# A change to a kernel

A Trainium2 kernel in raw Bass. Each change is traced through the code before it is run; then its result is given, and at the end why.

## The inputs

The reference program's inputs, by name, type and shape:

~~~text
x: float32 [32, 112, 512]
ctx_2048: float32 [32, 375, 512]
mask_Bx1xSxS2_ff0: float32 [32, 1, 112, 375]
L0_xattn_Wq: float32 [512, 512]
L0_xattn_bq: float32 [512]
L0_xattn_Wk: float32 [512, 128]
L0_xattn_bk: float32 [128]
L0_xattn_Wv: float32 [512, 128]
L0_xattn_bv: float32 [128]
L0_xattn_Wo: float32 [512, 512]
L0_xattn_bo: float32 [512]
L0_xattn_gamma: float32 [512]
L0_xattn_beta: float32 [512]
L1_xattn_Wq: float32 [512, 512]
L1_xattn_bq: float32 [512]
L1_xattn_Wk: float32 [512, 128]
L1_xattn_bk: float32 [128]
L1_xattn_Wv: float32 [512, 128]
L1_xattn_bv: float32 [128]
L1_xattn_Wo: float32 [512, 512]
L1_xattn_bo: float32 [512]
L1_xattn_gamma: float32 [512]
L1_xattn_beta: float32 [512]
~~~

## The kernel

This version passes the check below. Parts that the changes do not touch are left out, as marked.

~~~python
import concourse.bass as bass
from concourse import mybir
from contextlib import ExitStack
F32 = mybir.dt.float32
BF16 = mybir.dt.bfloat16
U32 = mybir.dt.uint32
I32 = mybir.dt.int32
ALU = mybir.AluOpType
ACT = mybir.ActivationFunctionType
AX_X = mybir.AxisListType.X
B, S, S2, D = 32, 112, 375, 512
NH, NKV, HD = 32, 8, 16
NG = NH // NKV
LAYERS = 2
P = 128
DC = D // P
KC = 3
KCS = S2 // KC
GL = NG * S
SCALE = float(HD) ** -0.5
EPS = 1e-6
LOWEST = -3.0e38
TERMS = [(0, 0), (0, 1), (1, 0), (1, 1), (0, 2), (2, 0)]
NT = len(TERMS)
KT = NT * HD
PARTS = 3
KM = KT + PARTS
PIECES = 12
HALF = PIECES // 2
NPV = PIECES // 2
RING = 4
HEADS_AT = [0, 0, 3, 3, 3, 3, 4, 3, 3, 3, 3, 4]
HEAD0 = [sum(HEADS_AT[:k]) for k in range(PIECES + 1)]
HH = NH // 2
NSTACK = 2 * NT
assert KCS * KC == S2 and HEAD0[-1] == NH and KM <= P and HEAD0[7] == HH
def units(L, i):
    main = i if L == 0 else i - 1
    ahead = i - 1 if L == 0 else i + 1
    post = ahead - 1
    proj = main + 1
    return main, ahead, post, proj
def exists(L, i):
    if i is None:
        return True, True, True, True
    return tuple(0 <= b < B for b in units(L, i))
def need(eng, sem, value):
    if isinstance(value, int) and value <= 0:
        return
    eng.wait_ge(sem, value)
def piece(k):
    half, chunk, pair = k // HALF, (k % HALF) // 2, k % 2
    return chunk, [4 * half + 2 * pair + j for j in range(2)]
def cross_attention_two_layers(nc, xT_d, x_d, ctxT_d, mask_d, mflat_d, W, out):
    with ExitStack() as ctx:
        def sb(name, shape, dt=F32):
            return ctx.enter_context(nc.sbuf_tensor(name, shape, dt))
        def ps(name, shape, dt=F32):
            return ctx.enter_context(nc.psum_tensor(name, shape, dt))
        def sem(name):
            return ctx.enter_context(nc.semaphore(name))
        def per_layer(make, name, *a):
            return [make(f"{name}{L}", *a) for L in range(LAYERS)]
# ... lines 64 to 69 left out
        bk = per_layer(sb, "bk", [P, 1])
        bv = per_layer(sb, "bv", [KCS, P])
        bo = per_layer(sb, "bo", [S, D])
        gamma = per_layer(sb, "gamma", [S, D])
        beta = per_layer(sb, "beta", [S, D])
        ident = sb("ident", [P, P])
        ident4 = sb("ident4", [S, NG, S])
        identb = sb("identb", [S, S], BF16)
        neghalf = sb("neghalf", [S, 1])
        pause = sb("pause", [S, 1])
        mflat = sb("mflat", [P, B * S * S2 // P], U32)
        mcol = sb("mcol", [P, 1])
        mrow = sb("mrow", [1, 2])
        mflag = sb("mflag", [1, 1], I32)
        ctxT = per_layer(sb, "ctxT", [P, DC, S2])
        xT = per_layer(sb, "xT", [P, DC, S])
        xin = sb("xin", [S, D])
        mask = per_layer(sb, "mask", [S, S2])
        qf = sb("qf", [P, GL])
        qr = sb("qr", [P, GL])
        qp = sb("qp", [P, PARTS, GL], BF16)
        kf = sb("kf", [P, S2])
        kr = sb("kr", [P, S2])
        kp = sb("kp", [P, PARTS, S2], BF16)
        qs = per_layer(sb, "qs", [P, NKV, GL], BF16)
        ks = per_layer(sb, "ks", [P, NKV, S2], BF16)
        vs = per_layer(sb, "vs", [KCS, KC, NKV, HD, 2])
        scratch = sb("scratch", [S, S2])
        mx = per_layer(sb, "mx", [S, NH])
        mr = sb("mr", [S, HH])
        mp = sb("mp", [S, 2 * PARTS, HH], BF16)
        mT = sb("mT", [PARTS * HH, S], BF16)
        probs = sb("probs", [KCS, RING, 2, GL])
        oraw = [sb(f"oraw{h}", [P, GL]) for h in range(2)]
        oc = sb("oc", [P, GL])
        osum = sb("osum", [P, GL])
        orec = sb("orec", [P, GL])
        on = sb("on", [P, GL])
        res = per_layer(sb, "res", [S, D])
        tsum = sb("tsum", [S, D])
        stats = sb("stats", [S, 6])
        mv = sb("mv", [S, 2])
# ... lines 112 to 119 left out
        job = ps("job", [P, 512])
        jobb = job[:, :].bitcast(BF16)
        w_in = sem("w_in")
        mf_in = sem("mf_in")
# ... lines 124 to 126 left out
        flag_col = sem("flag_col")
        flag_row = sem("flag_row")
        flag_ok = sem("flag_ok")
        ctx_in = per_layer(sem, "ctx_in")
# ... lines 131 to 133 left out
        k_ps = per_layer(sem, "k_ps")
        v_ps = per_layer(sem, "v_ps")
        q_ps = per_layer(sem, "q_ps")
        o_ps = per_layer(sem, "o_ps")
        t_ps = sem("t_ps")
        mt_ps = per_layer(sem, "mt_ps")
        k_evac = per_layer(sem, "k_evac")
# ... lines 141 to 149 left out
        v_ready = per_layer(sem, "v_ready")
# ... lines 151 to 162 left out
        o_in = per_layer(sem, "o_in")
        o_rec = per_layer(sem, "o_rec")
        on_ready = per_layer(sem, "on_ready")
        res_ready = per_layer(sem, "res_ready")
        o_evac = per_layer(sem, "o_evac")
# ... lines 168 to 173 left out
        NW = 10 * LAYERS
        block = ctx.enter_context(nc.Block())
        @block.sync
        def _(sp):
            def load_ctx(L, b):
                sp.dma_start(ctxT[L][:, :, :].rearrange("p a b -> p (a b)"), ctxT_d[b]).then_inc(ctx_in[L], 16)
            def load_mask(L, b):
                sp.dma_start(mask[L][:, :], mask_d[b]).then_inc(mask_in[L], 16)
            def load_xT(b):
                sp.dma_start(xT[0][:, :, :].rearrange("p a b -> p (a b)"), xT_d[b]).then_inc(xT_in, 16)
            def load_x(b):
                sp.dma_start(xin[:, :], x_d[b]).then_inc(x_in, 16)
            def stack_terms(L, h, dst, src, which):
                for t, parts in enumerate(TERMS):
                    sp.dma_start(dst[HD * t:HD * t + HD, 4 * h:4 * h + 4, :].rearrange("d g n -> d (g n)"),
                                 src[64 * h:64 * h + 64, parts[which], :]).then_inc(stack[L][h], 16)
            def max_rows(L, h, count):
                need(sp, mt_evac[L], count)
                sp.dma_start(qs[L][KT:KM, 4 * h:4 * h + 4, :].rearrange("p g n -> p (g n)"), mT[:, :])\
                  .then_inc(m_rows[L][h], 16)
            def outputs(L, h, count):
                need(sp, pv_evac[L][h], count)
                for dst, r0 in ((oc, 0), (osum, 1)):
                    sp.dma_start(dst[64 * h:64 * h + 64, :], oraw[h][r0::2, :]).then_inc(o_in[L], 16)
            def slot(L, i, has):
                main, ahead, post, proj = units(L, i)
                m_ok, a_ok, p_ok, j_ok = has
                O = 1 - L
                def count(value):
                    return value if isinstance(value, int) else sp.snap(value)
# ... lines 204 to 207 left out
                scores_half, scores_all = count(PIECES * main + HALF), count(PIECES * main + PIECES)
                if L == 0 and j_ok:
                    need(sp, q_ps[0], projs)
                    load_xT(projs)
                if L == 0 and m_ok:
                    need(sp, res_ready[0], mains)
                    load_x(mains)
                if p_ok:
                    outputs(O, 1, aheads)
                if m_ok:
                    max_rows(L, 1, main_half2)
                if a_ok and not (isinstance(ahead, int) and ahead + 1 >= B):
                    need(sp, v_ps[O], aheads1)
                    load_ctx(O, aheads1)
                if j_ok:
                    need(sp, k_p3[L], projs1)
                    need(sp, sc_ps[L], scores_half)
                    stack_terms(L, 0, ks[L], kp, 1)
                if m_ok:
                    if p_ok:
                        need(sp, on_ready[O], aheads)
                    outputs(L, 0, projs)
                if p_ok and O == 1:
                    need(sp, y_ready[1], aheads)
                    sp.dma_start(out[post], y[1][:, :]).then_inc(out_done, 16)
                if a_ok:
                    max_rows(O, 0, ahead_half1)
                if j_ok:
                    need(sp, sc_ps[L], scores_all)
                    load_mask(L, projs)
# ... lines 238 to 241 left out
            def load_rows(L):
                for dst, key in ((bv, "bv"), (bo, "bo"), (gamma, "gamma"), (beta, "beta")):
                    n = dst[L].shape[0]
                    sp.dma_start(dst[L][:, :], W[L][key].to_broadcast([n, dst[L].shape[1]])).then_inc(w_in, 16)
            for L in range(LAYERS):
                sp.dma_start(wk[L][:, :, :].rearrange("p a b -> p (a b)"), W[L]["Wk"]).then_inc(w_in, 16)
                load_ctx(L, 0)
                sp.dma_start(wq[L][:, :, :, :].rearrange("p a b c -> p (a b c)"), W[L]["Wq"]).then_inc(w_in, 16)
                sp.dma_start(wv[L][:, :, :].rearrange("p a b -> p (a b)"), W[L]["Wv"]).then_inc(w_in, 16)
                sp.dma_start(wo[L][:, :, :].rearrange("p a b -> p (a b)"), W[L]["Wo"]).then_inc(w_in, 16)
                sp.dma_start(bq[L][:, :], W[L]["bq"]).then_inc(w_in, 16)
                sp.dma_start(bk[L][:, :], W[L]["bk"]).then_inc(w_in, 16)
                load_rows(L)
            sp.dma_start(mflat[:, :], mflat_d).then_inc(mf_in, 16)
            sp.wait_ge(consts, 1)
            run(sp, slot)
            sp.wait_ge(out_done, 16 * B)
        @block.gpsimd
        def _(pool):
            nc.gpsimd.memset(ident[:, :], 0.0).then_inc(ids, 1)
            nc.gpsimd.memset(ident4[:, :, :], 0.0).then_inc(ids, 1)
            nc.gpsimd.memset(neghalf[:, :], -0.5).then_inc(ids, 1)
            pool.wait_ge(ids, 3)
            nc.gpsimd.affine_select(out=ident[:, :], in_=ident[:, :], compare_op=ALU.not_equal, fill=1.0,
                                    base=0, pattern=[[-1, P]], channel_multiplier=1).then_inc(idd, 1)
            nc.gpsimd.affine_select(out=ident4[:, :, :], in_=ident4[:, :, :], compare_op=ALU.not_equal, fill=1.0,
                                    base=0, pattern=[[0, NG], [-1, S]], channel_multiplier=1).then_inc(idd, 1)
            def slot(L, i, has):
                main, ahead, post, proj = units(L, i)
                m_ok, a_ok, p_ok, j_ok = has
                O = 1 - L
                if p_ok and O == 0:
                    need(pool, x_in, 16 * (post + 1))
                    need(pool, o_evac[0], post)
                    nc.gpsimd.tensor_tensor(res[0][:, :], xin[:, :], bo[0][:, :], ALU.add).then_inc(res_ready[0], 1)
                if j_ok:
                    need(pool, k_p1[L], proj + 1)
# ... lines 279 to 281 left out
                if p_ok:
# ... lines 283 to 289 left out
                    else:
                        need(pool, t_ps, post)
                        need(pool, res_ready[1], post)
                    nc.gpsimd.tensor_tensor(y[O][:, :], zg[:, :], beta[O][:, :], ALU.add).then_inc(y_ready[O], 1)
                if a_ok and O == 1:
                    need(pool, y_ready[0], ahead + 1)
                    need(pool, o_evac[1], ahead)
                    nc.gpsimd.tensor_tensor(res[1][:, :], y[0][:, :], bo[1][:, :], ALU.add).then_inc(res_ready[1], 1)
                if j_ok:
                    need(pool, q_p1[L], proj + 1)
# ... lines 300 to 305 left out
        def _(act):
            def slot(L, i, has):
                main, ahead, post, proj = units(L, i)
                m_ok, a_ok, p_ok, j_ok = has
                O = 1 - L
                def exp(k):
                    if not m_ok:
                        return
                    need(act, sc_ps[L], PIECES * main + k + 1)
                    if k >= RING:
                        need(act, pv_ps[L], NPV * main + (k - RING) // 2 + 1)
                    elif p_ok:
                        need(act, pv_ps[O], NPV * post + (PIECES - RING + k) // 2 + 1)
                    nc.scalar.activation(probs[:, k % RING, :, :], sc[k % 2][0:KCS, :, 0:GL], ACT.Exp)\
                      .then_inc(exp_done[L], 1)
                def pv_out(U, h, b, before):
                    need(act, pv_ps[U], NPV * b + 3 * (h + 1))
                    if before is not None:
                        need(act, o_in[before[0]], 64 * before[1] + 32 * (h + 1))
                    nc.scalar.copy(oraw[h][:, :], pv[:, 0:GL]).then_inc(pv_evac[U][h], 1)
                def m_out(U, h, b, rows):
                    need(act, mt_ps[U], 2 * b + h + 1)
                    if rows is not None:
                        need(act, m_rows[rows[0]][1 - h], 16 * rows[1])
                    nc.scalar.copy(mT[:, :], jobb[0:PARTS * HH, 0:S]).then_inc(mt_evac[U], 1)
                for k in range(PIECES):
                    exp(k)
                    if k == 1 and p_ok:
                        first, last = isinstance(main, int) and main < 1, isinstance(main, int) and main > B
                        pv_out(O, 1, post, (O, post - 1) if last else None if first else (L, main - 1))
                    if k == 2 and m_ok:
                        m_out(L, 1, main, (L, main + 1))
                    if k == 4 and j_ok:
                        need(act, k_ps[L], proj + 1)
                        if a_ok:
                            need(act, k_r[O], ahead + 1)
                            need(act, stack[O][0], 16 * NSTACK * (ahead + 1))
                            need(act, stack[O][1], 16 * NSTACK * (ahead + 1))
                        nc.scalar.activation(kf[:, :], job[:, 0:S2], ACT.Identity, bias=bk[L][:, 0:1])\
                          .then_inc(k_evac[L], 1)
                        need(act, k_evac[L], proj + 1)
                        nc.scalar.copy(kp[:, 0, :], kf[:, :]).then_inc(k_p1[L], 1)
                    if k == 5 and j_ok:
                        need(act, k_r[L], proj + 1)
                        nc.scalar.copy(kp[:, 1, :], kr[:, :]).then_inc(k_p2[L], 1)
                    if k == 7 and m_ok:
                        pv_out(L, 0, main, (O, post) if p_ok else None)
                    if k == 8 and a_ok:
                        m_out(O, 0, ahead, (L, main + 1) if m_ok else None)
                    if k == 9 and p_ok and O == 0:
                        need(act, t_ps, post + 1)
                        need(act, q_ps[1], post)
                        nc.scalar.copy(xT[1][:, :, :].rearrange("p a b -> p (a b)"), job[:, 0:GL])\
                          .then_inc(xT_ready, 1)
                    if k == 10 and j_ok:
# ... lines 361 to 375 left out
        def _(dve):
            for L in range(LAYERS):
                nc.vector.memset(qs[L][:, :, :].bitcast(U32), 0)
                nc.vector.memset(ks[L][:, :, :], 1.0)
                nc.vector.memset(vs[L][:, :, :, :, 1], 1.0)
            last = nc.vector.memset(mp[:, :, :], 0.0)
            last.then_inc(consts, 1)
            dve.wait_ge(w_in, 16 * NW)
            for L in range(LAYERS):
                nc.vector.tensor_scalar(bqs[L][:, :], bq[L][:, :], SCALE, None, ALU.mult).then_inc(consts, 1)
            dve.wait_ge(idd, 2)
            nc.vector.tensor_copy(identb[:, :], ident[0:S, 0:S]).then_inc(idd, 1)
            dve.wait_ge(mf_in, 16)
            nc.vector.tensor_reduce(mcol[:, :], mflat[:, :], AX_X, ALU.max).then_inc(flag_col, 1)
            dve.wait_ge(flag_row, 1)
            nc.vector.tensor_reduce(mrow[:, 0:1], job[0:1, 0:P], AX_X, ALU.max).then_inc(flag_ok, 1)
            dve.wait_ge(flag_ok, 1)
            nc.vector.tensor_scalar(mflag[:, :], mrow[:, 0:1], 0.0, None, ALU.is_gt).then_inc(flag_ok, 1)
            def slots(masked):
                def slot(L, i, has):
                    main, ahead, post, proj = units(L, i)
                    m_ok, a_ok, p_ok, j_ok = has
                    O = 1 - L
                    def maximum(hh):
                        need(dve, ms_ps[O], NH * ahead + hh + 1)
                        if masked:
                            nc.vector.tensor_tensor(scratch[:, :], ms[hh % 2][0:S, 0:S2], mask[O][:, :], ALU.add)\
                              .then_inc(m_masked[O], 1)
                            need(dve, m_masked[O], NH * ahead + hh + 1)
                            nc.vector.tensor_reduce(mx[O][:, hh:hh + 1], scratch[:, :], AX_X, ALU.max)\
                              .then_inc(max_done[O], 1)
                            need(dve, max_done[O], NH * ahead + hh + 1)
                        else:
                            nc.vector.tensor_reduce(mx[O][:, hh:hh + 1], ms[hh % 2][0:S, 0:S2], AX_X, ALU.max)\
                              .then_inc(max_done[O], 1)
                    def max_parts(U, h, b):
                        cols = mx[U][:, HH * h:HH * h + HH]
                        done = 4 * (2 * b + h)
                        need(dve, max_done[U], NH * b + HH * (h + 1))
                        if h == 1:
                            need(dve, mt_ps[U], 2 * b + 1)
                        elif m_ok:
                            need(dve, mt_ps[L], 2 * main + 2)
                        nc.vector.tensor_scalar(mp[:, 0, :], cols, -1.0, None, ALU.mult).then_inc(m_part[U], 1)
                        need(dve, m_part[U], done + 1)
                        nc.vector.scalar_tensor_tensor(out=mr[:, :], in0=cols, scalar=-1.0, in1=mp[:, 0, :],
                                                       op0=ALU.mult, op1=ALU.subtract).then_inc(m_part[U], 1)
                        need(dve, m_part[U], done + 2)
                        nc.vector.tensor_copy(mp[:, 1, :], mr[:, :]).then_inc(m_part[U], 1)
                        need(dve, m_part[U], done + 3)
                        nc.vector.tensor_tensor(mp[:, 2, :], mr[:, :], mp[:, 1, :], ALU.subtract)\
                          .then_inc(m_part[U], 1)
                    if m_ok:
                        max_parts(L, 1, main)
                    for k in range(PIECES):
                        if k == 3 and a_ok:
                            need(dve, v_ps[O], ahead + 1)
                            if p_ok:
                                need(dve, pv_ps[O], NPV * (post + 1))
                            nc.vector.tensor_tensor(
                                vs[O][:, :, :, :, 0], job[0:KCS, 0:KC * P].rearrange("p (c g d) -> p c g d", c=KC, d=HD),
                                bv[O][:, :].rearrange("p (g d) -> p g d", d=HD).unsqueeze(1)
                                .to_broadcast([KCS, KC, NKV, HD]), ALU.add).then_inc(v_ready[O], 1)
                        if a_ok:
                            if k == 2:
                                need(dve, mask_in[O], 16 * (ahead + 1))
                            for hh in range(HEAD0[k], HEAD0[k + 1]):
                                maximum(hh)
                        if k in (3, 4) and p_ok:
                            c0 = (k - 3) * GL // 2
                            if k == 3:
                                need(dve, o_in[O], 64 * (post + 1))
                            nc.vector.reciprocal(orec[:, c0:c0 + GL // 2], osum[:, c0:c0 + GL // 2])\
                              .then_inc(o_rec[O], 1)
                        if k == 4 and p_ok:
                            need(dve, o_rec[O], 2 * (post + 1))
                            nc.vector.tensor_tensor(on[:, :], oc[:, :], orec[:, :], ALU.mult)\
                              .then_inc(on_ready[O], 1)
                        if k == 6 and p_ok:
                            need(dve, o_ps[O], post + 1)
                            need(dve, res_ready[O], post + 1)
                            nc.vector.tensor_tensor(tsum[:, :], job[0:S, 0:D], res[O][:, :], ALU.add)\
                              .then_inc(o_evac[O], 1)
                            need(dve, o_evac[O], post + 1)
                            nc.vector.bn_stats(stats[:, :], tsum[:, :]).then_inc(ln[O], 1)
                            need(dve, ln[O], 3 * post + 1)
                            nc.vector.memset(pause[:, :], 0.0)
                            nc.vector.bn_aggr(mv[:, :], stats[:, :]).then_inc(ln[O], 1)
                            need(dve, ln[O], 3 * post + 2)
                            nc.vector.tensor_scalar(veps[:, :], mv[:, 1:2], EPS, None, ALU.add).then_inc(ln[O], 1)
                        if k == 7:
                            if a_ok:
                                max_parts(O, 0, ahead)
                            if p_ok:
                                need(dve, rs_ready[O], post + 1)
                                nc.vector.tensor_scalar(z[:, :], tsum[:, :], mv[:, 0:1], rstd[:, 0:1], ALU.subtract,
                                                        ALU.mult).then_inc(z_ready[O], 1)
                return slot
            dve.wait_ge(flag_ok, 2)
            any_mask = dve.value_load(mflag[0:1, 0:1], min_val=0, max_val=1)
            with dve.If(any_mask == 0):
# ... lines 477 to 480 left out
        def _(pe):
            def slots(masked):
                def slot(L, i, has):
                    main, ahead, post, proj = units(L, i)
                    m_ok, a_ok, p_ok, j_ok = has
                    O = 1 - L
                    job_free = [(q_evac[O], NG * (ahead + 1)) if a_ok else (mt_evac[L], 2 * main + 1) if m_ok else None]
                    def take_job_bank():
                        if job_free[0] is not None:
                            need(pe, *job_free[0])
                    def scores(k):
                        chunk, groups = piece(k)
                        if k == 0 or k == HALF:
                            need(pe, m_rows[L][k // HALF], 16 * (main + 1))
                        if k >= 2:
                            need(pe, exp_done[L], PIECES * main + k - 1)
                        elif p_ok:
                            need(pe, exp_done[O], PIECES * post + PIECES - 1 + k)
                        rows = slice(KCS * chunk, KCS * chunk + KCS)
                        for j, g in enumerate(groups):
                            last = nc.tensor.matmul(sc[k % 2][0:KCS, j, 0:GL], ks[L][0:KM, g, rows], qs[L][0:KM, g, :],
                                                    start=True, stop=not masked)
                            if masked:
                                last = nc.tensor.matmul(sc[k % 2][0:KCS, j, 0:GL], mask[L][:, rows],
                                                        ident4[:, :, :].rearrange("p c l -> p (c l)"),
                                                        start=False, stop=True)
                        last.then_inc(sc_ps[L], 1)
                    def maximum(hh):
                        if hh % HH == 0:
                            need(pe, stack[O][hh // HH], 16 * NSTACK * (ahead + 1))
                        if hh >= 2:
                            need(pe, max_done[O], NH * ahead + hh - 1)
                        elif m_ok:
                            need(pe, max_done[L], NH * main + NH - 1 + hh)
                        g, c = hh // NG, hh % NG
                        nc.tensor.matmul(ms[hh % 2][0:S, 0:S2], qs[O][0:KT, g, S * c:S * c + S], ks[O][0:KT, g, :],
                                         start=True, stop=True).then_inc(ms_ps[O], 1)
                    def values(U, q, b, before):
                        half, chunk = q // KC, q % KC
                        need(pe, exp_done[U], PIECES * b + 2 * q + 2)
                        if q == 0:
                            need(pe, v_ready[U], b + 1)
                            if before is not None:
                                need(pe, pv_evac[before[0]][1], before[1] + 1)
                        if q == KC:
                            need(pe, pv_evac[U][0], b + 1)
                        for j in range(4):
                            last = nc.tensor.matmul(pv[32 * j:32 * j + 32, 0:GL], vs[U][:, chunk, 4 * half + j, :, :].rearrange("s d two -> s (d two)"),
                                                    probs[:, (2 * q + j // 2) % RING, j % 2, :],
                                                    start=(chunk == 0), stop=(chunk == KC - 1))
                        last.then_inc(pv_ps[U], 1)
                    def max_columns(U, h, b):
                        take_job_bank()
                        need(pe, m_part[U], 4 * (2 * b + h + 1))
                        nc.tensor.transpose(jobb[0:2 * PARTS * HH, 0:S], mp[:, :, :].rearrange("p a b -> p (a b)"),
                                            identb[:, :]).then_inc(mt_ps[U], 1)
                        job_free[0] = (mt_evac[U], 2 * b + h + 1)
                    def project_values():
                        take_job_bank()
                        need(pe, ctx_in[O], 16 * (ahead + 1))
                        for c in range(KC):
                            for t in range(DC):
                                last = nc.tensor.matmul(job[0:KCS, P * c:P * c + P], ctxT[O][:, t, KCS * c:KCS * c + KCS],
                                                        wv[O][:, t, :], start=(t == 0), stop=(t == DC - 1))
                        last.then_inc(v_ps[O], 1)
                        job_free[0] = (v_ready[O], ahead + 1)
                    def project_keys():
                        take_job_bank()
                        need(pe, ctx_in[L], 16 * (proj + 1))
                        for t in range(DC):
                            last = nc.tensor.matmul(job[:, 0:S2], wk[L][:, t, :], ctxT[L][:, t, :],
                                                    start=(t == 0), stop=(t == DC - 1))
                        last.then_inc(k_ps[L], 1)
                        job_free[0] = (k_evac[L], proj + 1)
                    def project_outputs():
                        take_job_bank()
                        need(pe, on_ready[O], post + 1)
                        for c in range(NG):
                            last = nc.tensor.matmul(job[0:S, 0:D], on[:, S * c:S * c + S], wo[O][:, c, :],
                                                    start=(c == 0), stop=(c == NG - 1))
                        last.then_inc(o_ps[O], 1)
                        job_free[0] = (o_evac[O], post + 1)
                    def transpose_rows():
                        take_job_bank()
                        need(pe, y_ready[0], post + 1)
                        for t in range(DC):
                            last = nc.tensor.transpose(job[:, S * t:S * t + S], y[0][:, P * t:P * t + P], ident[0:S, 0:S])
                        last.then_inc(t_ps, 1)
                        job_free[0] = (xT_ready, post + 1)
                    def project_queries(c0):
                        if c0 == 0:
                            take_job_bank()
                            if L == 0:
                                need(pe, xT_in, 16 * (proj + 1))
                            else:
                                need(pe, xT_ready, proj + 1)
                        for c in (c0, c0 + 1):
                            for t in range(DC):
                                last = nc.tensor.matmul(job[:, S * c:S * c + S], wq[L][:, t, c, :], xT[L][:, t, :],
                                                        start=(t == 0), stop=(t == DC - 1))
                        if c0:
                            last.then_inc(q_ps[L], 1)
                    for k in range(PIECES):
                        if m_ok:
                            scores(k)
                        if k == 0 and p_ok:
                            values(O, NPV - 1, post, None)
                        if k == 1 and m_ok:
                            max_columns(L, 1, main)
                        if k == 2 and a_ok:
                            project_values()
                        if k == 3 and j_ok:
                            project_keys()
                        if a_ok:
                            for hh in range(HEAD0[k], HEAD0[k + 1]):
                                maximum(hh)
                        if k == 5 and p_ok:
                            project_outputs()
                        if k == 7 and a_ok:
                            max_columns(O, 0, ahead)
                        if k == 8 and p_ok and O == 0:
                            transpose_rows()
                        if k == 9 and j_ok:
                            project_queries(0)
                        if k == 10 and j_ok:
                            project_queries(2)
                        if k >= 2 and k % 2 == 0 and m_ok:
                            values(L, (k - 2) // 2, main, (O, post) if p_ok else None)
                return slot
            pe.wait_ge(idd, 3)
            pe.wait_ge(w_in, 16 * NW)
            pe.wait_ge(flag_col, 1)
            nc.tensor.transpose(job[0:1, 0:P], mcol[:, :], ident[:, :]).then_inc(flag_row, 1)
            pe.wait_ge(flag_ok, 2)
            any_mask = pe.value_load(mflag[0:1, 0:1], min_val=0, max_val=1)
            with pe.If(any_mask == 0):
                run(pe, slots(False))
            with pe.Else():
                run(pe, slots(True))
def run(eng, slot):
    FIRST, STEADY, LAST = -1, 3, B - 2
    for i in range(FIRST, STEADY):
        for L in range(LAYERS):
            slot(L, i, exists(L, i))
    with eng.Fori(STEADY, LAST) as i:
        for L in range(LAYERS):
            slot(L, i, exists(L, None))
    for i in range(LAST, B + 2):
        for L in range(LAYERS):
            slot(L, i, exists(L, i))
def kernel(**inputs):
# ... lines 632 to 636 left out
    def put(name, a):
        a = np.ascontiguousarray(a)
        arrays["in_" + name] = a
        return nc.dram_tensor("in_" + name, a.shape, mybir.dt.from_np(a.dtype), kind="ExternalInput").ap()
    x = np.asarray(inputs["x"])
    c = np.asarray(inputs["ctx_2048"])
    m = np.asarray(inputs["mask_Bx1xSxS2_ff0"])
    xT_d = put("xT", x.reshape(B, S, DC, P).transpose(0, 3, 2, 1).reshape(B, P, DC * S))
    x_d = put("x", x)
    ctxT_d = put("ctxT", c.reshape(B, S2, DC, P).transpose(0, 3, 2, 1).reshape(B, P, DC * S2))
    mask_d = put("mask", m.reshape(B, S, S2))
    mflat_d = put("mask_bits", m.reshape(P, B * S * S2 // P).view(np.uint32))
    W = []
    for L in range(LAYERS):
        w = {k: np.asarray(inputs[f"L{L}_xattn_{k}"])
             for k in ("Wq", "bq", "Wk", "bk", "Wv", "bv", "Wo", "bo", "gamma", "beta")}
        W.append({
            "Wq": put(f"Wq{L}", w["Wq"].reshape(DC, P, 2, 4, NG, HD).transpose(1, 0, 4, 2, 5, 3).reshape(P, DC * D)),
            "Wk": put(f"Wk{L}", w["Wk"].reshape(DC, P, 2, 4, HD).transpose(1, 0, 2, 4, 3).reshape(P, DC * P)),
            "Wv": put(f"Wv{L}", w["Wv"].reshape(DC, P, P).transpose(1, 0, 2).reshape(P, DC * P)),
            "Wo": put(f"Wo{L}", w["Wo"].reshape(NKV, NG, HD, D).transpose(0, 2, 1, 3).reshape(P, NG * D)),
            "bq": put(f"bq{L}", w["bq"].reshape(2, 4, NG, HD).transpose(0, 3, 1, 2).reshape(P, NG)),
            "bk": put(f"bk{L}", w["bk"].reshape(2, 4, HD).transpose(0, 2, 1).reshape(P, 1)),
# ... lines 660 to 664 left out
    out = nc.dram_tensor("out", (B, S, D), F32, kind="ExternalOutput").ap()
# ... lines 666 to 669 left out
~~~

## The check

Each version is built for the chip and then run in the instruction-level simulator with its race detector on. The run must end, and the outputs must be finite and agree with the reference within bounds. A version can fail by a data race, a semaphore race, a deadlock, NaN or inf, wrong values, a read of memory that it has not written, or a refusal by the build. The simulator fills memory that was never written with NaN and refuses most reads of bytes that still belong to an earlier tile. The race detector takes semaphore waits and drains, with what follows from them, as order. Queue order serves between TensorE's matmuls and transposes, except in the row-tile case below; on another engine it does not order a compute instruction's write after an earlier compute instruction's read, whatever the distance. It also counts as data races, when nothing orders them, two engines on one PSUM bank and 32-partition quadrant, reads included; two matmuls from different row tiles of one tiling mode into one bank and quadrant; and two Pool instructions in which different Q7 cores both read or both write the same 16 partitions, the cores being counted from each operand's start partition. A wait on an engine's compute instruction covers its earlier compute instructions. Most reads of SBUF or PSUM bytes last written under another tensor's name are refused, padding included.

## Change 1, to the kernel above

~~~diff
--- before.py
+++ after.py
@@ -25,10 +25,12 @@
 KT = NT * HD
 PARTS = 3
 KM = KT + PARTS
+MLOADS = 2
+MROW = B * S * S2 // (MLOADS * KCS)
 PIECES = 12
 HALF = PIECES // 2
 NPV = PIECES // 2
-RING = 4
+RING = 6
 HEADS_AT = [0, 0, 3, 3, 3, 3, 4, 3, 3, 3, 3, 4]
 HEAD0 = [sum(HEADS_AT[:k]) for k in range(PIECES + 1)]
 HH = NH // 2
@@ -77,8 +79,8 @@
         identb = sb("identb", [S, S], BF16)
         neghalf = sb("neghalf", [S, 1])
         pause = sb("pause", [S, 1])
-        mflat = sb("mflat", [P, B * S * S2 // P], U32)
-        mcol = sb("mcol", [P, 1])
+        mcols = sb("mcols", [KCS, MLOADS])
+        mcol = sb("mcol", [KCS, 1])
         mrow = sb("mrow", [1, 2])
         mflag = sb("mflag", [1, 1], I32)
         ctxT = per_layer(sb, "ctxT", [P, DC, S2])
@@ -100,6 +102,7 @@
         mp = sb("mp", [S, 2 * PARTS, HH], BF16)
         mT = sb("mT", [PARTS * HH, S], BF16)
         probs = sb("probs", [KCS, RING, 2, GL])
+        mbits = probs[:, :, :, :].rearrange("p a b c -> p (a b c)").bitcast(U32)[:, 0:MROW]
         oraw = [sb(f"oraw{h}", [P, GL]) for h in range(2)]
         oc = sb("oc", [P, GL])
         osum = sb("osum", [P, GL])
@@ -216,9 +219,6 @@
                     outputs(O, 1, aheads)
                 if m_ok:
                     max_rows(L, 1, main_half2)
-                if a_ok and not (isinstance(ahead, int) and ahead + 1 >= B):
-                    need(sp, v_ps[O], aheads1)
-                    load_ctx(O, aheads1)
                 if j_ok:
                     need(sp, k_p3[L], projs1)
                     need(sp, sc_ps[L], scores_half)
@@ -227,6 +227,9 @@
                     if p_ok:
                         need(sp, on_ready[O], aheads)
                     outputs(L, 0, projs)
+                if a_ok and not (isinstance(ahead, int) and ahead + 1 >= B):
+                    need(sp, v_ps[O], aheads1)
+                    load_ctx(O, aheads1)
                 if p_ok and O == 1:
                     need(sp, y_ready[1], aheads)
                     sp.dma_start(out[post], y[1][:, :]).then_inc(out_done, 16)
@@ -252,7 +255,9 @@
                 sp.dma_start(bq[L][:, :], W[L]["bq"]).then_inc(w_in, 16)
                 sp.dma_start(bk[L][:, :], W[L]["bk"]).then_inc(w_in, 16)
                 load_rows(L)
-            sp.dma_start(mflat[:, :], mflat_d).then_inc(mf_in, 16)
+            for n in range(MLOADS):
+                need(sp, flag_col, n)
+                sp.dma_start(mbits, mflat_d[n]).then_inc(mf_in, 16)
             sp.wait_ge(consts, 1)
             run(sp, slot)
             sp.wait_ge(out_done, 16 * B)
@@ -330,12 +335,12 @@
                     nc.scalar.copy(mT[:, :], jobb[0:PARTS * HH, 0:S]).then_inc(mt_evac[U], 1)
                 for k in range(PIECES):
                     exp(k)
-                    if k == 1 and p_ok:
+                    if k == 0 and p_ok:
                         first, last = isinstance(main, int) and main < 1, isinstance(main, int) and main > B
                         pv_out(O, 1, post, (O, post - 1) if last else None if first else (L, main - 1))
-                    if k == 2 and m_ok:
+                    if k == 0 and m_ok:
                         m_out(L, 1, main, (L, main + 1))
-                    if k == 4 and j_ok:
+                    if k == 3 and j_ok:
                         need(act, k_ps[L], proj + 1)
                         if a_ok:
                             need(act, k_r[O], ahead + 1)
@@ -345,7 +350,7 @@
                           .then_inc(k_evac[L], 1)
                         need(act, k_evac[L], proj + 1)
                         nc.scalar.copy(kp[:, 0, :], kf[:, :]).then_inc(k_p1[L], 1)
-                    if k == 5 and j_ok:
+                    if k == 4 and j_ok:
                         need(act, k_r[L], proj + 1)
                         nc.scalar.copy(kp[:, 1, :], kr[:, :]).then_inc(k_p2[L], 1)
                     if k == 7 and m_ok:
@@ -385,10 +390,13 @@
                 nc.vector.tensor_scalar(bqs[L][:, :], bq[L][:, :], SCALE, None, ALU.mult).then_inc(consts, 1)
             dve.wait_ge(idd, 2)
             nc.vector.tensor_copy(identb[:, :], ident[0:S, 0:S]).then_inc(idd, 1)
-            dve.wait_ge(mf_in, 16)
-            nc.vector.tensor_reduce(mcol[:, :], mflat[:, :], AX_X, ALU.max).then_inc(flag_col, 1)
+            for n in range(MLOADS):
+                dve.wait_ge(mf_in, 16 * (n + 1))
+                nc.vector.tensor_reduce(mcols[:, n:n + 1], mbits, AX_X, ALU.max).then_inc(flag_col, 1)
+            dve.wait_ge(flag_col, MLOADS)
+            nc.vector.tensor_reduce(mcol[:, :], mcols[:, :], AX_X, ALU.max).then_inc(flag_col, 1)
             dve.wait_ge(flag_row, 1)
-            nc.vector.tensor_reduce(mrow[:, 0:1], job[0:1, 0:P], AX_X, ALU.max).then_inc(flag_ok, 1)
+            nc.vector.tensor_reduce(mrow[:, 0:1], job[0:1, 0:KCS], AX_X, ALU.max).then_inc(flag_ok, 1)
             dve.wait_ge(flag_ok, 1)
             nc.vector.tensor_scalar(mflag[:, :], mrow[:, 0:1], 0.0, None, ALU.is_gt).then_inc(flag_ok, 1)
             def slots(masked):
@@ -408,6 +416,11 @@
                         else:
                             nc.vector.tensor_reduce(mx[O][:, hh:hh + 1], ms[hh % 2][0:S, 0:S2], AX_X, ALU.max)\
                               .then_inc(max_done[O], 1)
+                    def reciprocal(n):
+                        if n == 0:
+                            need(dve, o_in[O], 64 * (post + 1))
+                        nc.vector.reciprocal(orec[:, S * n:S * n + S], osum[:, S * n:S * n + S])\
+                          .then_inc(o_rec[O], 1)
                     def max_parts(U, h, b):
                         cols = mx[U][:, HH * h:HH * h + HH]
                         done = 4 * (2 * b + h)
@@ -428,7 +441,7 @@
                     if m_ok:
                         max_parts(L, 1, main)
                     for k in range(PIECES):
-                        if k == 3 and a_ok:
+                        if k == 8 and a_ok:
                             need(dve, v_ps[O], ahead + 1)
                             if p_ok:
                                 need(dve, pv_ps[O], NPV * (post + 1))
@@ -436,26 +449,28 @@
                                 vs[O][:, :, :, :, 0], job[0:KCS, 0:KC * P].rearrange("p (c g d) -> p c g d", c=KC, d=HD),
                                 bv[O][:, :].rearrange("p (g d) -> p g d", d=HD).unsqueeze(1)
                                 .to_broadcast([KCS, KC, NKV, HD]), ALU.add).then_inc(v_ready[O], 1)
+                        if k == 6 and p_ok:
+                            need(dve, o_ps[O], post + 1)
+                            need(dve, res_ready[O], post + 1)
+                            nc.vector.tensor_tensor(tsum[:, :], job[0:S, 0:D], res[O][:, :], ALU.add)\
+                              .then_inc(o_evac[O], 1)
+                        if k == 7 and a_ok:
+                            max_parts(O, 0, ahead)
                         if a_ok:
                             if k == 2:
                                 need(dve, mask_in[O], 16 * (ahead + 1))
                             for hh in range(HEAD0[k], HEAD0[k + 1]):
                                 maximum(hh)
-                        if k in (3, 4) and p_ok:
-                            c0 = (k - 3) * GL // 2
-                            if k == 3:
-                                need(dve, o_in[O], 64 * (post + 1))
-                            nc.vector.reciprocal(orec[:, c0:c0 + GL // 2], osum[:, c0:c0 + GL // 2])\
-                              .then_inc(o_rec[O], 1)
-                        if k == 4 and p_ok:
-                            need(dve, o_rec[O], 2 * (post + 1))
+                                if k in (2, 3) and p_ok and hh - HEAD0[k] < 2:
+                                    reciprocal(2 * (k - 2) + hh - HEAD0[k])
+                        elif k in (2, 3) and p_ok:
+                            reciprocal(2 * (k - 2))
+                            reciprocal(2 * (k - 2) + 1)
+                        if k == 3 and p_ok:
+                            need(dve, o_rec[O], 4 * (post + 1))
                             nc.vector.tensor_tensor(on[:, :], oc[:, :], orec[:, :], ALU.mult)\
                               .then_inc(on_ready[O], 1)
                         if k == 6 and p_ok:
-                            need(dve, o_ps[O], post + 1)
-                            need(dve, res_ready[O], post + 1)
-                            nc.vector.tensor_tensor(tsum[:, :], job[0:S, 0:D], res[O][:, :], ALU.add)\
-                              .then_inc(o_evac[O], 1)
                             need(dve, o_evac[O], post + 1)
                             nc.vector.bn_stats(stats[:, :], tsum[:, :]).then_inc(ln[O], 1)
                             need(dve, ln[O], 3 * post + 1)
@@ -464,8 +479,6 @@
                             need(dve, ln[O], 3 * post + 2)
                             nc.vector.tensor_scalar(veps[:, :], mv[:, 1:2], EPS, None, ALU.add).then_inc(ln[O], 1)
                         if k == 7:
-                            if a_ok:
-                                max_parts(O, 0, ahead)
                             if p_ok:
                                 need(dve, rs_ready[O], post + 1)
                                 nc.vector.tensor_scalar(z[:, :], tsum[:, :], mv[:, 0:1], rstd[:, 0:1], ALU.subtract,
@@ -535,31 +548,37 @@
                         nc.tensor.transpose(jobb[0:2 * PARTS * HH, 0:S], mp[:, :, :].rearrange("p a b -> p (a b)"),
                                             identb[:, :]).then_inc(mt_ps[U], 1)
                         job_free[0] = (mt_evac[U], 2 * b + h + 1)
-                    def project_values():
-                        take_job_bank()
-                        need(pe, ctx_in[O], 16 * (ahead + 1))
-                        for c in range(KC):
+                    def project_values(chunks):
+                        if 0 in chunks:
+                            take_job_bank()
+                            need(pe, ctx_in[O], 16 * (ahead + 1))
+                        for c in chunks:
                             for t in range(DC):
                                 last = nc.tensor.matmul(job[0:KCS, P * c:P * c + P], ctxT[O][:, t, KCS * c:KCS * c + KCS],
                                                         wv[O][:, t, :], start=(t == 0), stop=(t == DC - 1))
-                        last.then_inc(v_ps[O], 1)
-                        job_free[0] = (v_ready[O], ahead + 1)
-                    def project_keys():
-                        take_job_bank()
-                        need(pe, ctx_in[L], 16 * (proj + 1))
-                        for t in range(DC):
+                        if KC - 1 in chunks:
+                            last.then_inc(v_ps[O], 1)
+                            job_free[0] = (v_ready[O], ahead + 1)
+                    def project_keys(chunks):
+                        if 0 in chunks:
+                            take_job_bank()
+                            need(pe, ctx_in[L], 16 * (proj + 1))
+                        for t in chunks:
                             last = nc.tensor.matmul(job[:, 0:S2], wk[L][:, t, :], ctxT[L][:, t, :],
                                                     start=(t == 0), stop=(t == DC - 1))
-                        last.then_inc(k_ps[L], 1)
-                        job_free[0] = (k_evac[L], proj + 1)
-                    def project_outputs():
-                        take_job_bank()
-                        need(pe, on_ready[O], post + 1)
-                        for c in range(NG):
+                        if DC - 1 in chunks:
+                            last.then_inc(k_ps[L], 1)
+                            job_free[0] = (k_evac[L], proj + 1)
+                    def project_outputs(heads):
+                        if 0 in heads:
+                            take_job_bank()
+                            need(pe, on_ready[O], post + 1)
+                        for c in heads:
                             last = nc.tensor.matmul(job[0:S, 0:D], on[:, S * c:S * c + S], wo[O][:, c, :],
                                                     start=(c == 0), stop=(c == NG - 1))
-                        last.then_inc(o_ps[O], 1)
-                        job_free[0] = (o_evac[O], post + 1)
+                        if NG - 1 in heads:
+                            last.then_inc(o_ps[O], 1)
+                            job_free[0] = (o_evac[O], post + 1)
                     def transpose_rows():
                         take_job_bank()
                         need(pe, y_ready[0], post + 1)
@@ -567,50 +586,71 @@
                             last = nc.tensor.transpose(job[:, S * t:S * t + S], y[0][:, P * t:P * t + P], ident[0:S, 0:S])
                         last.then_inc(t_ps, 1)
                         job_free[0] = (xT_ready, post + 1)
-                    def project_queries(c0):
-                        if c0 == 0:
+                    def project_queries(heads):
+                        if 0 in heads:
                             take_job_bank()
                             if L == 0:
                                 need(pe, xT_in, 16 * (proj + 1))
                             else:
                                 need(pe, xT_ready, proj + 1)
-                        for c in (c0, c0 + 1):
+                        for c in heads:
                             for t in range(DC):
                                 last = nc.tensor.matmul(job[:, S * c:S * c + S], wq[L][:, t, c, :], xT[L][:, t, :],
                                                         start=(t == 0), stop=(t == DC - 1))
-                        if c0:
+                        if NG - 1 in heads:
                             last.then_inc(q_ps[L], 1)
                     for k in range(PIECES):
+                        head = iter(range(HEAD0[k], HEAD0[k + 1]) if a_ok else ())
+                        def next_maximum(n=1):
+                            for hh in [h for _, h in zip(range(n), head)]:
+                                maximum(hh)
                         if m_ok:
                             scores(k)
+                        next_maximum()
+                        if k == 1 and j_ok:
+                            project_keys((0, 1))
+                        if k == 2 and j_ok:
+                            project_keys((2, 3))
+                        if k == 4 and p_ok:
+                            project_outputs((0,))
+                        if k == 5 and p_ok:
+                            project_outputs((2,))
+                        if k == 6 and a_ok:
+                            project_values((0,))
+                        if k == 7 and a_ok:
+                            project_values((2,))
+                        if k == 9 and j_ok:
+                            project_queries((0,))
+                        if k == 10 and j_ok:
+                            project_queries((2,))
+                        next_maximum()
                         if k == 0 and p_ok:
                             values(O, NPV - 1, post, None)
-                        if k == 1 and m_ok:
+                        if k >= 2 and k % 2 == 0 and m_ok:
+                            values(L, (k - 2) // 2, main, (O, post) if p_ok else None)
+                        next_maximum()
+                        if k == 0 and m_ok:
                             max_columns(L, 1, main)
-                        if k == 2 and a_ok:
-                            project_values()
-                        if k == 3 and j_ok:
-                            project_keys()
-                        if a_ok:
-                            for hh in range(HEAD0[k], HEAD0[k + 1]):
-                                maximum(hh)
+                        if k == 4 and p_ok:
+                            project_outputs((1,))
                         if k == 5 and p_ok:
-                            project_outputs()
-                        if k == 7 and a_ok:
+                            project_outputs((3,))
+                        if k == 6 and a_ok:
+                            project_values((1,))
+                        if k == 8 and a_ok:
                             max_columns(O, 0, ahead)
+                        if k == 9 and j_ok:
+                            project_queries((1,))
+                        if k == 10 and j_ok:
+                            project_queries((3,))
+                        next_maximum(NH)
                         if k == 8 and p_ok and O == 0:
                             transpose_rows()
-                        if k == 9 and j_ok:
-                            project_queries(0)
-                        if k == 10 and j_ok:
-                            project_queries(2)
-                        if k >= 2 and k % 2 == 0 and m_ok:
-                            values(L, (k - 2) // 2, main, (O, post) if p_ok else None)
                 return slot
             pe.wait_ge(idd, 3)
             pe.wait_ge(w_in, 16 * NW)
-            pe.wait_ge(flag_col, 1)
-            nc.tensor.transpose(job[0:1, 0:P], mcol[:, :], ident[:, :]).then_inc(flag_row, 1)
+            pe.wait_ge(flag_col, MLOADS + 1)
+            nc.tensor.transpose(job[0:1, 0:KCS], mcol[:, :], ident[0:KCS, 0:KCS]).then_inc(flag_row, 1)
             pe.wait_ge(flag_ok, 2)
             any_mask = pe.value_load(mflag[0:1, 0:1], min_val=0, max_val=1)
             with pe.If(any_mask == 0):
@@ -645,7 +685,7 @@
     x_d = put("x", x)
     ctxT_d = put("ctxT", c.reshape(B, S2, DC, P).transpose(0, 3, 2, 1).reshape(B, P, DC * S2))
     mask_d = put("mask", m.reshape(B, S, S2))
-    mflat_d = put("mask_bits", m.reshape(P, B * S * S2 // P).view(np.uint32))
+    mflat_d = put("mask_bits", m.reshape(MLOADS, KCS, MROW).view(np.uint32))
     W = []
     for L in range(LAYERS):
         w = {k: np.asarray(inputs[f"L{L}_xattn_{k}"])
~~~

### Trace

1. Hunks in order.
- Constants: adds `MLOADS = 2`, `MROW`; `RING` 4 to 6.
- SBUF: `mflat` goes, `mcols` comes, `mcol` has 125 rows, `mbits` is a U32 view of `probs`.
- SP: `load_ctx(O, aheads1)` moves after `outputs(L, 0, projs)`; the mask bits arrive in two DMAs gated by `flag_col`.
- ACT: `pv_out(O,1)` k 1→0, `m_out(L,1)` 2→0, key evacuation 4→3, `kp[:,1]` copy 5→4.
- DVE: two reductions and a merge for the flag; reciprocals in four quarters; `vs` write k 3→8; `tsum` add and `max_parts(O,0)` ahead of the heads of k 6 and 7.
- PE: projections of the `job` bank split and moved; `max_columns` at k 0 and 8; flag transpose of 125 rows.
- Host: mask reshaped to `(MLOADS, KCS, MROW)`.

2. Shapes of the flag path. KCS = 125, so MROW = 32·112·375/250 = 5376. `probs` holds 6·2·448 = 5376 fp32 per partition, so `mbits` covers it exactly and stays in bounds. Space shrinks: `mflat` took 42000 B per partition, and `probs` grows by 2·2·448·4 = 7168 B. The transpose takes [125,1] with a [125,125] identity into `job[0:1, 0:KCS]`, and DVE reads just those 125 columns.

3. Order of the flag path. Load 0 has no wait (`need` returns at 0). DVE waits `mf_in` 16, reduces, and increments `flag_col` to 1. SP waits for 1 before load 1 overwrites `mbits`. DVE waits 32, reduces, waits `flag_col` 2, merges to 3; PE waits `MLOADS + 1` = 3. Each semaphore has one increment in flight here, so no wait can be met by a mixture. The weight loads that DVE's `w_in` wait needs are all issued before SP's flag wait, so there is no cycle.

4. Can the first Exp overwrite `probs` while the mask bits are still being read? The first `exp` waits `sc_ps`, which PE gives after `flag_ok` 2. DVE reaches that through `flag_row` and its own `flag_ok` 1, after both reductions. Ordered. The readers of `mbits` use the tensor `probs` itself, written by the DMA under that name.

5. RING 6. Piece k uses slot k % 6, and 12 is a multiple of 6. `exp(6)` waits for NPV·main + 1, i.e. pieces 0 and 1 consumed. `exp(0)` of the next slot waits (6+0)//2+1 = 4, covering pieces 6 and 7; `exp(5)` waits 6, met by `values(O, NPV - 1, post, None)` at k = 0. `values` reads `(2 * q + j // 2) % RING`. Consistent.

6. The head iterator. `zip(range(n), head)` exhausts `range` first, so no head is lost. For k = 3, heads 3, 4, 5 go in three calls; for k = 6, heads 12 to 15, the last through `next_maximum(NH)`. Every head of k is issued within k, in order.

7. The `job` bank in a middle slot. Takers on PE:
- k 0 `max_columns(L,1)` waits `q_evac[O]`.
- k 1–2 keys wait `mt_evac[L]` 2·main+2, ACT k 0.
- k 4–5 outputs wait `k_evac`, ACT k 3.
- k 6–7 values wait `o_evac`, DVE k 6.
- k 8 `max_columns(O,0)` waits `v_ready`, DVE k 8, then transposes wait `mt_evac`.
- k 9–10 queries wait `xT_ready` or `mt_evac`.
No other job write falls between the halves of a split group. Keys use t 0,1 then 2,3, outputs c 0,1 then 2,3, so one `start` each. Values finish chunk 0 before chunk 1 starts; the Trainium skill's PSUM page says a `first_mm` clears bits and not data, so finished chunks survive.

8. Deadlock, k = 0. PE: `scores(0)`, `values(O,5)`, `max_columns(L,1)`. ACT: `exp(0)`, `pv_out(O,1)` on `pv_ps`, `m_out` on `mt_ps`. DVE's `max_parts(L,1)` needs only heads of the previous slot and `mt_ps` 2·main+1. PE's transpose wants `q_evac[O]`, for queries of the previous slot; part of that evacuation is left out, but its place there is unchanged. No wait points forward.

9. k = 2 to 4. DVE runs head 0 and then `reciprocal(0)`, waiting `o_in[O]` 64·(post+1). SP's `outputs(O,1)` needs `pv_evac` from ACT k 0 and sits before any wait on this slot's later work. Indices: k 2 gives 0, 1; k 3 gives 2, 3; widths 112·4 = 448. `on` waits `o_rec` 4·(post+1). PE's k 4 outputs wait `on_ready` of DVE k 3, and head 5 was issued at PE k 3. ACT k 3 waits `k_ps` of PE k 2, and `k_r[O]`, `stack[O]` of the previous slot. It closes.

10. k = 6 to 8. PE issues head 12 (needs heads to 10), then waits `o_evac`; DVE does that add before head 12, on `o_ps` from PE k 5. DVE k 7 `max_parts(O,0)` needs 16 heads, all in k ≤ 6, and `mt_ps[L]` from PE k 0. At PE k 8, head 21 needs head 19's reduction; DVE reaches that after `v_ready`, which needs `v_ps` from PE k 7. `values(L,3)` needs `pv_evac[L][0]`, ACT k 7, on three values groups, the third at PE k 6. ACT k 8 `m_out` waits PE k 8. Closed.

11. SP order. `load_ctx` now waits behind `outputs(L,0)`, i.e. ACT k 7, and then for `v_ps` from PE k 7. Neither depends on later SP entries. The loaded context is for the next slot's keys at k 1, which wait `ctx_in`. The key projection of that ctxT came one slot earlier, so `v_ps` covers both readers.

12. Overwrites after reads. `vs[O]` waits `pv_ps[O]` NPV·(post+1). `tsum` at k 6 against the previous `z`: DVE's later self-wait on `o_rec` covers it. `orec` against the previous `on`: the self-wait on `o_evac` follows it. In a middle slot `mp` waits `mt_ps`. `mr` is written after a self-wait on `m_part`. `kf` at ACT k 3 keeps the same waits as it had. Without `a_ok` in slot (0,0), `m_out` at k 0 follows PE's heads, which waited for both stacks of that batch, so `kp` is free.

13. Ends. Slot (0,-1) has only keys and queries, with `job_free` None then `k_evac`. Slot (1,-1) has heads and values, first taking `q_evac[0]` 4. Slot (0,33) has `post` 31 alone: outputs take no bank wait, but `on_ready` follows ACT's `pv_out`, and a wait on that covers the earlier `m_out`. The `elif` branch issues the four reciprocals there.

14. Weighing: no changed line leads to a cycle, an unordered overwrite or a wrong index. The riskiest access is `mbits` inside `probs`; `need(sp, flag_col, n)` together with PE's wait on `flag_ok` 2 closes it. The remaining doubt is in the left-out ACT, Pool and SP lines. The forecast is a pass.

Verdict before the run: it passes the check (chance of passing: 88 in 100).

### Result

The version passed the check.

## Why change 1 passed

A near version deadlocked:

~~~text
DeadlockException: Deadlock detected!
simulate(): machine quiescent with 20 timeline(s) still parked — deadlock:
  core 0 I-1011: parked on SemWait { wait: SyncWait { sync_type: semaphore, id: 123, ant_name: Some("mt_ps0"), wait_mode: sem_ge_imm, wait_value: Some(3), wait_reg: None }, receive_overhead_ns: 8 }
  core 0 I-151: parked on SemWait { wait: SyncWait { sync_type: semaphore, id: 116, ant_name: Some("v_ps0"), wait_mode: sem_ge_imm, wait_value: Some(2), wait_reg: None }, receive_overhead_ns: 0 }
[cut]
~~~

From that version to this one:

~~~diff
--- before.py
+++ after.py
@@ -220,7 +220,4 @@
                 if m_ok:
                     max_rows(L, 1, main_half2)
-                if a_ok and not (isinstance(ahead, int) and ahead + 1 >= B):
-                    need(sp, v_ps[O], aheads1)
-                    load_ctx(O, aheads1)
                 if j_ok:
                     need(sp, k_p3[L], projs1)
@@ -231,4 +228,7 @@
                         need(sp, on_ready[O], aheads)
                     outputs(L, 0, projs)
+                if a_ok and not (isinstance(ahead, int) and ahead + 1 >= B):
+                    need(sp, v_ps[O], aheads1)
+                    load_ctx(O, aheads1)
                 if p_ok and O == 1:
                     need(sp, y_ready[1], aheads)
@@ -450,4 +450,9 @@
                                 bv[O][:, :].rearrange("p (g d) -> p g d", d=HD).unsqueeze(1)
                                 .to_broadcast([KCS, KC, NKV, HD]), ALU.add).then_inc(v_ready[O], 1)
+                        if k == 6 and p_ok:
+                            need(dve, o_ps[O], post + 1)
+                            need(dve, res_ready[O], post + 1)
+                            nc.vector.tensor_tensor(tsum[:, :], job[0:S, 0:D], res[O][:, :], ALU.add)\
+                              .then_inc(o_evac[O], 1)
                         if k == 7 and a_ok:
                             max_parts(O, 0, ahead)
@@ -467,8 +472,4 @@
                               .then_inc(on_ready[O], 1)
                         if k == 6 and p_ok:
-                            need(dve, o_ps[O], post + 1)
-                            need(dve, res_ready[O], post + 1)
-                            nc.vector.tensor_tensor(tsum[:, :], job[0:S, 0:D], res[O][:, :], ALU.add)\
-                              .then_inc(o_evac[O], 1)
                             need(dve, o_evac[O], post + 1)
                             nc.vector.bn_stats(stats[:, :], tsum[:, :]).then_inc(ln[O], 1)
~~~

The risky place is the k 6 hand-over of the `job` bank. PE issues head 12, then `project_values((0,))`, whose `take_job_bank()` waits `o_evac[O]`; head 13 comes only after it. The version holds because DVE runs the `tsum` add, which gives `o_evac`, before `maximum(hh)` for heads 12 to 15.

In the near version the add stood after those heads. DVE would wait `ms_ps` for head 13 while PE waits `o_evac` before issuing it: a two-engine cycle, read from the code. The message fits it. Slot (1, 0), with `ahead` 1 and `post` 0, is the first to have both. There ACT's `m_out` at k 8 waits `mt_ps0` 3, and SP's `load_ctx` waits `v_ps0` 2, both later on PE's queue. These are victims; I-1011 is likely ACT and I-151 likely SP. The PE and DVE waits, `o_evac0` 1 and `ms_ps0` 46, are in no printed line.

The SP move closes no cycle in the printed lines, since PE's k 6 and k 7 need nothing that SP issues after it; the SP move alone is not run. In the kernel before the change the next `job` taker after `project_outputs` was `max_columns(O, 0, ahead)` at k 7, after all of k 6's heads.

On a chip. No chip run of this version is shown, and a pass in the simulator leaves that open.

The trace in hindsight. The forecast was right. Step 10 decided it: "DVE does that add before head 12" is the exact line the near version lacked. Recounted: 1344000 / 250 = 5376 words; heads 12 to 15 at k 6; head 21 needs reductions up to head 19; NG · 1 = 4 in slot (1, -1). Step 14 ranked `mbits` as riskiest, and step 3's waits do close it, but the near run shows the k 6 order as the tight place. Step 8 rested partly on the left-out `q_evac` lines, and step 14 left the doubt over ACT, Pool and SP lines open; the pass settles these for the check only.

To carry over. When PE work that takes a shared PSUM bank is moved between two items of a two-deep PE–DVE ping-pong, check that the DVE instruction releasing the bank stands before DVE's wait for the item PE issues after the take.
